# A change to a kernel

A Trainium2 kernel in raw Bass. Each change is traced through the code before it is run; then its result is given, and at the end why.

## The inputs

From the reference program:

~~~python
kernel_name = 'mk_gnn_resnorm_d1_gnn_r8_97a9ef'
~~~

The reference program's inputs, by name, type and shape:

~~~text
x: float32 [6250, 128]
src: int32 [206250]
dst: int32 [206250]
edge_type_6: int32 [206250]
node_type_3: int32 [6250]
L0_gnn_Wk: float32 [2, 3, 128, 128]
L0_gnn_Wq: float32 [2, 3, 128, 128]
L0_gnn_Wv: float32 [2, 3, 128, 128]
L0_gnn_Wa: float32 [2, 3, 128, 128]
L0_gnn_pri: float32 [2, 8, 6]
L0_gnn_Watt: float32 [2, 8, 6, 16, 16]
L0_gnn_Wmsg: float32 [2, 8, 6, 16, 16]
L0_gnn_skip: float32 [2, 3]
~~~

## The kernel

This version passes the check below. Parts that the changes do not touch are left out, as marked.

~~~python
from contextlib import ExitStack
import concourse.bass as bass
from concourse import mybir
ALU = mybir.AluOpType
ACT = mybir.ActivationFunctionType
F32 = mybir.dt.float32
BF16 = mybir.dt.bfloat16
I32 = mybir.dt.int32
X_AXIS = mybir.AxisListType.X
P = 128
N, D, H = 6250, 128, 8
HD = D // H
NT, ET, L = 3, 6, 2
E = 206250
EPS = 1e-5
BIG = 2.0 ** 100
TE = P
CT = P // H
QT = 4
NQ = CT // QT
NCH = -(-E // (TE * CT))
TILES = NCH * CT
NG = -(-TILES // P)
FULL = E // TE
REST = E - FULL * TE
GL = TILES - (NG - 1) * P
NPAD = 6400
NB = 256
NBLK = NPAD // NB
XT = -(-N // P)
XR = N - (XT - 1) * P
ROW = 2 * D
M_A, M_C, M_D, M_AM, M_CM, M_DM, M_W = 0, 129, 257, 385, 513, 641, 770
R_A, R_C, R_CR, R_AR, R_W = 0, 16, 32, 48, 128
STEPS = [
# ... lines 36 to 41 left out
K_DVE = len(STEPS)
FEW = ("max_left", "sum_left", "sum_pick", "sum_picked", "sum_first", "sum_all", "max_first", "sum_right_top")
PE_STEPS = ["max_rows", "max_cols", "sum_rows", "sum_cols", "weights_e", "factor_cols"]
K_PE = len(PE_STEPS)
ACT_STEPS = ["alpha", "exps", "weights_sb"]
K_ACT = len(ACT_STEPS)
class Chunk:
    def __init__(self, l, turn, k):
        self.l, self.turn, self.k = l, turn, k
        self.c = turn * 6 + k
# ... lines 52 to 55 left out
    def quarters(self, q):
        return self.all * NQ + (q + 1)
    def before(self, n):
        if isinstance(self.turn, int) and self.c < n:
            return None
        return Chunk(self.l, self.turn, self.k - n)
def wait(eng, sem, value):
    if not (isinstance(value, int) and value <= 0):
        eng.wait_ge(sem, value)
def over_chunks(eng, l, body):
    def step(turn, k):
        chunks = [Chunk(l, turn, n) for n in (k, k - 1, k - 2, k + 1)]
        if isinstance(turn, int):
# ... lines 69 to 79 left out
def hgt_kernel(nc, x, src, dst, etype, ntype, Wk, Wq, Wv, Wa, pri, Watt, Wmsg, skip, out):
    table = nc.dram_tensor("kv_table", [NPAD * ET, ROW], F32).ap()
    queries = nc.dram_tensor("queries", [NPAD, D], F32).ap()
    dst_pad = nc.dram_tensor("dst_pad", [TILES, TE], I32).ap()
    places = nc.dram_tensor("places", [TILES, TE], BF16).ap()
    edge_masks = nc.dram_tensor("edge_masks", [TILES, M_W], BF16).ap()
    tile_masks = nc.dram_tensor("tile_masks", [NCH, R_W], F32).ap()
    with ExitStack() as kept:
        def sb(name, shape, dt=F32, ctx=kept):
            return ctx.enter_context(nc.sbuf_tensor(name, shape, dt))
        def sem(name):
            return kept.enter_context(nc.semaphore(name))
        banks = [kept.enter_context(nc.psum_tensor(f"bank{i}", [P, 512], F32)) for i in range(8)]
        x_t = sb("x_t", [P, NPAD])
        acc = sb("acc", [P, NPAD])
        ntype_b = sb("ntype_b", [P, NPAD], BF16)
        windows = sb("windows", [1, TILES], I32)
        edge_ix = sb("edge_ix", [P, NCH, 2 * CT], I32)
        ident = sb("ident", [P, P])
# ... lines 99 to 111 left out
        node_sems["table_out"] = [sem(f"table_out_{i}") for i in range(2)]
        edge_sems = edge_semaphores(sem)
        out_sems = {n: sem(n) for n in (
            "wa_in", "neg_exp", "gates", "wa_scaled", "h_masked", "mixed", "x_new", "x_rows", "rows_t",
            "resid", "stats", "aggr", "root", "norm_step", "normed", "stored")}
        for l in range(L):
            tables(nc, l, node_sems, banks, x_t, acc, ntype_b, Wk, Wq, Wv, pri, Watt, Wmsg, table, queries)
            edges(nc, l, edge_sems, banks, acc, edge_ix, windows, ident, ramp, tile_sel, head_sel,
                  head_rep, head_exp, head_sum, lane, table, queries, places, edge_masks, tile_masks)
            node_out(nc, l, out_sems, banks, x_t, acc, ntype_b, ident, Wa, skip, x, out)
def prepare(nc, sb, sem, banks, x, src, dst, etype, ntype, x_t, ntype_b, edge_ix, windows, ident, ramp,
            tile_sel, head_sel, head_rep, head_exp, head_sum, lane, dst_pad, places, edge_masks, tile_masks):
    with ExitStack() as ctx:
# ... lines 125 to 155 left out
        def tiles_view(a, g0, g1):
            return a[g0 * P * TE:g1 * P * TE].rearrange("(g p e) -> p g e", p=P, e=TE)
        with nc.Block() as block:
            @block.sync
            def _(sp):
                sp.dma_start(x_in[:, 0:XT - 1, :], x[0:(XT - 1) * P, :].rearrange("(b p) f -> p b f", p=P)).then_inc(x_loaded, 16)
                sp.dma_start(x_in[0:XR, XT - 1, :], x[(XT - 1) * P:N, :]).then_inc(x_loaded, 16)
                sp.wait_ge(filled, 4)
                g = (NG - 1) * P
                for tile, a in ((dst_i, dst), (src_i, src), (et_i, etype)):
                    sp.dma_start(tile[:, 0:NG - 1, :], tiles_view(a, 0, NG - 1)).then_inc(edges_in, 16)
                    sp.dma_start(tile[0:FULL - g, NG - 1, :], a[g * TE:FULL * TE].rearrange("(p e) -> p e", e=TE)).then_inc(edges_in, 16)
                    sp.dma_start(tile[FULL - g:FULL - g + 1, NG - 1, 0:REST], a[FULL * TE:E].rearrange("(p e) -> p e", p=1)).then_inc(edges_in, 16)
                sp.dma_start(ntype_i[:, :], ntype.rearrange("(a n) -> a n", a=1).to_broadcast([P, N])).then_inc(ntype_in, 16)
                sp.wait_ge(edges_in, 16 * 9)
                sp.dma_start(dst_pad[0:g, :].rearrange("(g p) e -> p g e", p=P), dst_i[:, 0:NG - 1, :]).then_inc(dst_padded, 16)
                sp.dma_start(dst_pad[g:TILES, :], dst_i[0:GL, NG - 1, :]).then_inc(dst_padded, 16)
                sp.wait_ge(dst_padded, 32)
                with nc.allow_non_contiguous_dma(reason="one node of each tile, once"):
                    by_chunk = dst_pad.rearrange("(c t) e -> c t e", t=CT)
                    sp.dma_start(first_i[:, :], by_chunk[:, :, 0]).then_inc(ends_in, 16)
                    sp.dma_start(last_i[:, 1:CT + 1], by_chunk[:, :, TE - 1]).then_inc(ends_in, 16)
                    sp.dma_start(last_i[1:NCH, 0:1], by_chunk[0:NCH - 1, CT - 1:CT, TE - 1]).then_inc(ends_in, 16)
                    sp.dma_start(windows[0:1, :], dst_pad[:, 0:1].rearrange("t a -> a t")).then_inc(windows_in, 16)
                sp.wait_ge(prep, 15)
                sp.dma_start(edge_masks[0:g, :].rearrange("(g p) m -> p g m", p=P), masks[:, 0:NG - 1, :]).then_inc(masks_out, 16)
                sp.dma_start(edge_masks[g:TILES, :], masks[0:GL, NG - 1, :]).then_inc(masks_out, 16)
                sp.wait_ge(places_made, 1)
                sp.dma_start(places[0:g, :].rearrange("(g p) m -> p g m", p=P), rel_h[:, 0:NG - 1, :]).then_inc(masks_out, 16)
                sp.dma_start(places[g:TILES, :], rel_h[0:GL, NG - 1, :]).then_inc(masks_out, 16)
                sp.wait_ge(rows_made, 9)
                sp.dma_start(tile_masks[:, :], rowm[:, :]).then_inc(masks_out, 16)
                sp.wait_ge(masks_out, 80)
                sp.wait_ge(windows_in, 16)
            @block.gpsimd
            def _(pool):
# ... lines 192 to 194 left out
                pool.memset(last_i[:, :], -1).then_inc(filled, 1)
                pool.memset(ident[:, :], 0.0).then_inc(ident_step, 1)
                pool.memset(head_rep[:, :], 0.0).then_inc(ident_step, 1)
                pool.memset(head_exp[:, :], 0.0).then_inc(ident_step, 1)
# ... lines 199 to 262 left out
            def _(pe):
                pe.wait_ge(consts, 1)
                pe.wait_ge(x_loaded, 32)
                for g in range(NT_GROUPS):
                    if g >= 2:
                        pe.wait_ge(put, g - 1)
                    for k, b in enumerate(range(g * 4, min(g * 4 + 4, XT))):
                        n = P if b < XT - 1 else XR
                        last = nc.tensor.transpose(banks[g % 2][:, k * P:k * P + n], x_in[0:n, b, :], ident[0:n, 0:n])
                    last.then_inc(turned, 1)
                pe.wait_ge(prep, 3)
                for g in range(NG):
                    pe.wait_ge(put, NT_GROUPS + g - 1)
                    n = P if g < NG - 1 else GL
                    bank = banks[(NT_GROUPS + g) % 2]
                    nc.tensor.transpose(bank[:, 0:n], row_f[0:n, g, :], ident[0:n, 0:n])
                    nc.tensor.transpose(bank[:, P:P + n], rel_f[0:n, g, :], ident[0:n, 0:n]).then_inc(turned, 1)
            @block.scalar
            def _(act):
                a = nc.scalar
                for g in range(NT_GROUPS):
                    act.wait_ge(turned, g + 1)
                    n = min(N, (g + 1) * 4 * P) - g * 4 * P
                    a.activation(x_t[:, g * 4 * P:g * 4 * P + n], banks[g % 2][:, 0:n], ACT.Copy).then_inc(put, 1)
                for g in range(NG):
                    act.wait_ge(turned, NT_GROUPS + g + 1)
                    n = P if g < NG - 1 else GL
                    c0, c1 = g * P // CT, (g * P + n) // CT
                    bank = banks[(NT_GROUPS + g) % 2]
                    a.activation(edge_ix[:, c0:c1, 0:CT], bank[:, 0:n].rearrange("p (c t) -> p c t", t=CT), ACT.Copy)
                    a.activation(edge_ix[:, c0:c1, CT:2 * CT].bitcast(F32), bank[:, P:P + n].rearrange("p (c t) -> p c t", t=CT), ACT.Copy).then_inc(put, 1)
NT_GROUPS = -(-XT // 4)
def tables(nc, l, s, banks, x_t, acc, ntype_b, Wk, Wq, Wv, pri, Watt, Wmsg, table, queries):
    HALF = ET // 2 * D
    with ExitStack() as ctx:
        def sb(name, shape, dt=F32):
            return ctx.enter_context(nc.sbuf_tensor(f"tab_{name}_{l}", shape, dt))
# ... lines 300 to 302 left out
        masked = sb("masked", [P, NT, NB])
        kv_t = sb("kv_t", [P, 2, NB])
        q_rows = sb("q_rows", [P, 2, D])
        rows = sb("rows", [P, 2, ET, 2, D])
        kv_ps, q_ps, tab_ps = banks[0], banks[1], banks[2:6]
        loads = 3 + 1 + 2 * H
        def blocks(b):
            return l * NBLK + b
        with nc.Block() as block:
            @block.sync
            def _(sp):
                for w, a in ((wk, Wk), (wv, Wv), (wq, Wq)):
                    sp.dma_start(w[:, :, :], a[l].rearrange("t k n -> k t n")).then_inc(s["w_in"], 16)
                with nc.allow_non_contiguous_dma(reason="48 values"):
                    sp.dma_start(prior[:, :], pri[l].rearrange("h (a t) -> h a t", a=1).to_broadcast([H, HD, ET])).then_inc(s["w_in"], 16)
                sp.wait_ge(s["bd_zero"], l + 1)
                for i, a in ((0, Watt), (1, Wmsg)):
                    for h in range(H):
                        r = slice(h * HD, (h + 1) * HD)
                        sp.dma_start(bd[r, i, :, r], a[l, h].rearrange("t d o -> d t o")).then_inc(s["w_in"], 16)
                with sp.Fori(0, NBLK) as b:
                    for i in range(2):
                        if i == 0:
                            sp.wait_ge(s["q_sb"], (blocks(b) + 1))
                            sp.dma_start(queries[bass.ds(b * NB, NB), :].rearrange("(i p) f -> p i f", p=P), q_rows[:, :, :]).then_inc(s["query_out"], 16)
                        sp.wait_ge(s["evac_act"], blocks(b) * 4 + 2 * (i + 1))
                        sp.wait_ge(s["evac_dve"], blocks(b) * 4 + 2 * (i + 1))
                        sp.dma_start(table[bass.ds(b * (NB * ET) + i * (P * ET), P * ET), :].rearrange("(p t) f -> p (t f)", t=ET),
                                     rows[:, i, :, :, :].rearrange("p t k f -> p (t k f)")).then_inc(s["table_out"][i], 16)
                sp.wait_ge(s["query_out"], (l + 1) * NBLK * 16)
                for i in range(2):
                    sp.wait_ge(s["table_out"][i], (l + 1) * NBLK * 16)
            @block.gpsimd
            def _(pool):
                pool.memset(bd[:, :, :, :], 0.0).then_inc(s["bd_zero"], 1)
                pool.memset(acc[:, :], 0.0).then_inc(s["acc_zero"], 1)
            @block.vector
            def _(dve):
                v = nc.vector
                def mask(b):
                    for t in range(NT):
                        v.scalar_tensor_tensor(masked[:, t, :], ntype_b[:, bass.ds(b * NB, NB)], float(t), x_t[:, bass.ds(b * NB, NB)],
                                               ALU.is_equal, ALU.mult).then_inc(s["masked"], 1)
                def evac(b):
                    for i in range(2):
                        for hf in range(2):
                            dve.wait_ge(s["tables_mm"], blocks(b) * 8 + (i * 4 + 2 + hf + 1))
                            if hf == 0:
                                yield i
                            v.tensor_copy(rows[:, i, 3 * hf:3 * hf + 3, 1, :], tab_ps[2 + hf][:, 0:HALF].rearrange("p (t f) -> p t f", f=D)).then_inc(s["evac_dve"], 1)
                mask(0)
                dve.wait_ge(s["w_in"], 16 * loads * (l + 1))
                v.scalar_tensor_tensor(bd[:, 0, :, :], bd[:, 0, :, :], 1.0 / float(HD) ** 0.5, prior[:, :].unsqueeze(2).to_broadcast([P, ET, D]),
                                       ALU.mult, ALU.mult).then_inc(s["bd_scaled"], 1)
                def block_of(b, more, reuse):
                    if more:
                        dve.wait_ge(s["kvq_done"], (blocks(b) + 1))
                        mask(b + 1)
                    for i in evac(b):
                        if reuse:
                            dve.wait_ge(s["table_out"][i], (blocks(b) * 16))
                block_of(0, True, l > 0)
                with dve.Fori(1, NBLK - 1) as b:
                    block_of(b, True, True)
                block_of(NBLK - 1, False, True)
            @block.tensor
            def _(pe):
                t_ = nc.tensor
                pe.wait_ge(s["w_in"], 16 * loads * (l + 1))
                pe.wait_ge(s["bd_scaled"], l + 1)
                def block_of(b, reuse):
                    pe.wait_ge(s["masked"], (blocks(b) + 1) * NT)
                    if reuse:
                        pe.wait_ge(s["q_sb"], blocks(b))
                        pe.wait_ge(s["kv_sb"], blocks(b))
                    for i, w in enumerate((wk, wv)):
                        for t in range(NT):
                            last = t_.matmul(kv_ps[:, i * NB:(i + 1) * NB], w[:, t, :], masked[:, t, :], start=(t == 0), stop=(t == NT - 1))
                    last.then_inc(s["tables_kv"], 1)
                    for i in range(2):
                        for t in range(NT):
                            last = t_.matmul(q_ps[:, i * D:(i + 1) * D], masked[:, t, i * P:(i + 1) * P], wq[:, t, :], start=(t == 0), stop=(t == NT - 1))
                    last.then_inc(s["kvq_done"], 1)
                    pe.wait_ge(s["kv_sb"], (blocks(b) + 1))
                    for i in range(2):
                        for kv in range(2):
                            for hf in range(2):
                                if i == 1:
                                    pe.wait_ge(s["evac_dve" if kv else "evac_act"], blocks(b) * 4 + (hf + 1))
                                elif reuse:
                                    pe.wait_ge(s["evac_dve" if kv else "evac_act"], blocks(b) * 4 - 2 + (hf + 1))
                                t_.matmul(tab_ps[2 * kv + hf][:, 0:HALF], kv_t[:, kv, i * P:(i + 1) * P],
                                          bd[:, kv, 3 * hf:3 * hf + 3, :].rearrange("p t f -> p (t f)"), start=True, stop=True).then_inc(s["tables_mm"], 1)
                block_of(0, l > 0)
                with pe.Fori(1, NBLK) as b:
                    block_of(b, True)
            @block.scalar
            def _(act):
                a = nc.scalar
                def block_of(b, reuse):
                    act.wait_ge(s["tables_kv"], (blocks(b) + 1))
                    if reuse:
                        act.wait_ge(s["tables_mm"], blocks(b) * 8)
                    a.activation(kv_t[:, :, :], kv_ps[:, :].rearrange("p (k n) -> p k n", k=2), ACT.Copy).then_inc(s["kv_sb"], 1)
                    act.wait_ge(s["kvq_done"], (blocks(b) + 1))
                    if reuse:
                        act.wait_ge(s["query_out"], (blocks(b) * 16))
                    a.activation(q_rows[:, :, :], q_ps[:, 0:2 * D].rearrange("p (i f) -> p i f", i=2), ACT.Copy).then_inc(s["q_sb"], 1)
                    for i in range(2):
                        for hf in range(2):
                            act.wait_ge(s["tables_mm"], blocks(b) * 8 + (i * 4 + hf + 1))
                            if hf == 0 and reuse:
                                act.wait_ge(s["table_out"][i], (blocks(b) * 16))
                            a.activation(rows[:, i, 3 * hf:3 * hf + 3, 0, :], tab_ps[hf][:, 0:HALF].rearrange("p (t f) -> p t f", f=D), ACT.Copy).then_inc(s["evac_act"], 1)
                block_of(0, l > 0)
                with act.Fori(1, NBLK) as b:
                    block_of(b, True)
def edge_semaphores(sem):
    one = ["indexed", "onehot_dist", "onehot", "spread_dist", "spread_made", "q_spread", "q_spread_sb", "keys_t", "products",
           "scores", "messages",
           "summed", "added", "stat_steps", "pe_steps", "act_steps", "carry_init"]
    s = {n: sem(n) for n in one}
    for n in ("masks_in", "places_in"):
        s[n] = [sem(f"{n}_{p}") for p in range(2)]
    for n, ring in (("rows_in", 3), ("queries_in", 2)):
        s[n] = [[sem(f"{n}_{p}_{q}") for q in range(NQ)] for p in range(ring)]
    return s
def edges(nc, l, s, banks, acc, edge_ix, windows, ident, ramp, tile_sel, head_sel, head_rep, head_exp,
          head_sum, lane, table, queries, places, edge_masks, tile_masks):
    with ExitStack() as ctx:
        def sb(name, shape, dt=F32):
            return ctx.enter_context(nc.sbuf_tensor(f"edge_{name}_{l}", shape, dt))
# ... lines 435 to 469 left out
        K_ADD = CT + 1
# ... lines 471 to 476 left out
        with nc.Block() as block:
            @block.sync
            def _(sp):
                regs = [sp.alloc_register(f"sp_window_{l}_{k}") for k in range(QT)]
                def body(ch, prev, older, nxt):
                    if ch is None:
                        return
                    p, was = ch.par, ch.before(2)
                    if was:
                        sp.wait_ge(s["spread_made"], was.quarters(NQ - 1))
                    sp.dma_start(pl[p][:, :], places[bass.ds(ch.c * CT, CT), :].rearrange("(a t) e -> a (t e)", a=1).to_broadcast([P, CT * TE])).then_inc(s["places_in"][p], 16)
                    for q in range(NQ):
                        if was:
                            sp.wait_ge(s["q_spread"], was.quarters(q))
                        sp.load(regs, windows[0:1, bass.ds(ch.c * CT + q * QT, QT)])
                        for k in range(QT):
                            w = sp.snap(regs[k], min_val=0, max_val=N)
                            sp.dma_start(qw[p][:, q * QT + k, :], queries[bass.ds(w, TE), :]).then_inc(s["queries_in"][p][q], 16)
                    if was:
                        sp.wait_ge(s["stat_steps"], stat(was, STEPS[-1]))
                    sp.dma_start(em[p][:, :], edge_masks[bass.ds(ch.c * CT, CT), :].rearrange("t (a m) -> t a m", a=1).to_broadcast([CT, H, M_W])).then_inc(s["masks_in"][p], 16)
                    sp.dma_start(tm[p][:, :], tile_masks[bass.ds(ch.c, 1), :].to_broadcast([H, R_W])).then_inc(s["masks_in"][p], 16)
                over_chunks(sp, l, body)
            @block.gpsimd
            def _(pool):
                def index(ch):
                    was = ch.before(3)
                    if was:
                        pool.wait_ge(s["keys_t"], was.quarters(NQ - 1))
                    pool.tensor_copy(ix[ch.tri][:, :], edge_ix[:, bass.ds(ch.c, 1), 0:CT].rearrange("p a k -> p (a k)")).then_inc(s["indexed"], 1)
                def body(ch, prev, older, nxt):
                    if ch is None:
                        return
                    was = ch.before(3)
                    if not ch.before(1):
                        index(ch)
                    pool.wait_ge(s["indexed"], ch.all + 1)
                    pool.nop(nofuse=True)
                    for q in range(NQ):
                        if was:
                            pool.wait_ge(s["messages"], was.quarters(q))
                            pool.nop(nofuse=True)
                        for j in range(q * QT, (q + 1) * QT):
                            pool.indirect_dma_start(kv[ch.tri][:, j, :], None, table[:, :],
                                                    bass.IndirectOffsetOnAxis(ap=ix[ch.tri][:, j:j + 1], axis=0)).then_inc(s["rows_in"][ch.tri][q], 16)
                        if nxt and q == 1:
                            index(nxt)
                over_chunks(pool, l, body)
# ... lines 525 to 679 left out
            def _(dve):
# ... lines 681 to 711 left out
                def stats(ch, more):
                    m, t = em[ch.par], tm[ch.par]
                    W = wave
# ... lines 715 to 724 left out
                    dve.wait_ge(s["scores"], ch.quarters(NQ - 1))
                    v.tensor_tensor_scan(W["fwd"][:, :], fwd_a, scores_t(ch), -BIG, ALU.add, ALU.max).then_inc(s["stat_steps"], 1)
                    own("run_max_fwd")
                    v.tensor_tensor_scan(rev(W["run"]), rev(m, TE, M_A + 1), rev(W["fwd"]), -BIG, ALU.add, ALU.max).then_inc(s["stat_steps"], 1)
                    own("run_max")
                    v.tensor_tensor(ends[0][:, :, :], W["run"][:, 0:TE:TE - 1].unsqueeze(2).to_broadcast([P, 2, CT]),
                                    tile_sel[:, :].unsqueeze(1).to_broadcast([P, 2, CT]), ALU.mult).then_inc(s["stat_steps"], 1)
                    yield
                    dve.wait_ge(s["pe_steps"], pe_stat(ch, "max_rows"))
                    v.tensor_tensor_scan(state[0][:, 1:CT + 1], t[:, R_A:R_A + CT], rows_ps(ch, 0)[:, CT:2 * CT], state[0][:, 0:1], ALU.add, ALU.max).then_inc(s["stat_steps"], 1)
                    own("max_carry")
                    v.tensor_tensor(sides[0][:, 0, :], state[0][:, 0:CT], t[:, R_C:R_C + CT], ALU.add).then_inc(s["stat_steps"], 1)
                    v.tensor_tensor(right[0][:, :], t[:, R_CR:R_CR + CT], rows_ps(ch, 0)[:, 1:CT + 1], ALU.add).then_inc(s["stat_steps"], 1)
                    own("max_right_in")
                    v.tensor_tensor(right[0][:, :], right[0][:, :], state[0][:, 1:CT + 1], ALU.max).then_inc(s["stat_steps"], 1)
                    own("max_right_top")
                    v.tensor_tensor_scan(rev(sides[0][:, 1, :], CT), rev(t, CT, R_AR), rev(right[0], CT), -BIG, ALU.add, ALU.max).then_inc(s["stat_steps"], 1)
                    v.tensor_copy(state[0][:, 0:1], state[0][:, CT:CT + 1]).then_inc(s["stat_steps"], 1)
                    yield
                    dve.wait_ge(s["pe_steps"], pe_stat(ch, "max_cols"))
                    v.tensor_tensor(picked[0][:, :, :], cols_ps(ch, 0).rearrange("p (a t) -> p a t", a=2), tile_sel[:, :].unsqueeze(1).to_broadcast([P, 2, CT]), ALU.mult).then_inc(s["stat_steps"], 1)
                    own("max_pick")
                    v.tensor_reduce(cols[0][:, :], picked[0][:, :, :], X_AXIS, ALU.add).then_inc(s["stat_steps"], 1)
                    own("max_picked")
                    v.scalar_tensor_tensor(W["first"][:, :], m[:, M_C:M_C + TE], cols[0][:, 0:1], W["run"][:, :], ALU.add, ALU.max).then_inc(s["stat_steps"], 1)
                    own("max_first")
                    v.scalar_tensor_tensor(W["all"][:, :], m[:, M_D:M_D + TE], cols[0][:, 1:2], W["first"][:, :], ALU.add, ALU.max).then_inc(s["stat_steps"], 1)
                    own("max_all")
                    v.tensor_tensor(W["shift"][:, :], scores_t(ch), W["all"][:, :], ALU.subtract).then_inc(s["stat_steps"], 1)
                    v.tensor_tensor(alpha_arg[:, :], cols[0][0:H, 0:1], W["all"][0:H, 0:1], ALU.subtract).then_inc(s["stat_steps"], 1)
                    yield
                    dve.wait_ge(s["act_steps"], act_stat(ch, "exps"))
                    v.tensor_tensor_scan(W["fwd"][:, :], m[:, M_AM:M_AM + TE], W["ea"][:, :], 0.0, ALU.mult, ALU.add).then_inc(s["stat_steps"], 1)
                    own("run_sum_fwd")
                    v.tensor_tensor_scan(rev(W["run"]), rev(m, TE, M_A + 1), rev(W["fwd"]), 0.0, ALU.add, ALU.max).then_inc(s["stat_steps"], 1)
                    own("run_sum")
                    v.tensor_tensor(ends[1][:, :, :], W["run"][:, 0:TE:TE - 1].unsqueeze(2).to_broadcast([P, 2, CT]),
                                    tile_sel[:, :].unsqueeze(1).to_broadcast([P, 2, CT]), ALU.mult).then_inc(s["stat_steps"], 1)
                    v.tensor_tensor(state[1][:, 0:1], state[1][:, 0:1], alpha[:, :], ALU.mult).then_inc(s["stat_steps"], 1)
                    yield
                    dve.wait_ge(s["pe_steps"], pe_stat(ch, "sum_rows"))
                    own("sum_carry_in")
                    v.tensor_tensor_scan(state[1][:, 1:CT + 1], t[:, f + R_A:f + R_A + CT], rows_ps(ch, 1)[:, CT:2 * CT], state[1][:, 0:1], ALU.mult, ALU.add).then_inc(s["stat_steps"], 1)
                    own("sum_carry")
                    v.tensor_tensor(sides[1][:, 0, :], state[1][:, 0:CT], t[:, f + R_C:f + R_C + CT], ALU.mult).then_inc(s["stat_steps"], 1)
                    v.tensor_tensor(right[1][:, :], t[:, f + R_CR:f + R_CR + CT], rows_ps(ch, 1)[:, 1:CT + 1], ALU.mult).then_inc(s["stat_steps"], 1)
                    own("sum_right_in")
                    v.tensor_tensor(right[1][:, :], right[1][:, :], state[1][:, 1:CT + 1], ALU.add).then_inc(s["stat_steps"], 1)
                    own("sum_right_top")
                    v.tensor_tensor_scan(rev(sides[1][:, 1, :], CT), rev(t, CT, f + R_AR), rev(right[1], CT), 0.0, ALU.mult, ALU.max).then_inc(s["stat_steps"], 1)
                    yield
                    dve.wait_ge(s["pe_steps"], pe_stat(ch, "sum_cols"))
                    v.tensor_tensor(picked[1][:, :, :], cols_ps(ch, 1).rearrange("p (a t) -> p a t", a=2), tile_sel[:, :].unsqueeze(1).to_broadcast([P, 2, CT]), ALU.mult).then_inc(s["stat_steps"], 1)
                    own("sum_pick")
                    v.tensor_reduce(cols[1][:, :], picked[1][:, :, :], X_AXIS, ALU.add).then_inc(s["stat_steps"], 1)
                    own("sum_picked")
                    v.scalar_tensor_tensor(W["first"][:, :], m[:, M_CM:M_CM + TE], cols[1][:, 0:1], W["run"][:, :], ALU.mult, ALU.add).then_inc(s["stat_steps"], 1)
                    own("sum_first")
                    v.scalar_tensor_tensor(W["all"][:, :], m[:, M_DM:M_DM + TE], cols[1][:, 1:2], W["first"][:, :], ALU.mult, ALU.max).then_inc(s["stat_steps"], 1)
                    own("sum_all")
                    v.reciprocal(W["inv"][:, :], W["all"][:, :]).then_inc(s["stat_steps"], 1)
                    own("sum_inverse")
                    v.tensor_tensor(W["wts"][:, :], W["ea"][:, :], W["inv"][:, :], ALU.mult).then_inc(s["stat_steps"], 1)
                    v.tensor_tensor(factor[:, :], state[1][:, 0:1], W["inv"][0:H, 0:1], ALU.mult).then_inc(s["stat_steps"], 1)
                    own("acc_factor")
                    v.tensor_copy(state[1][:, 0:1], state[1][:, CT:CT + 1]).then_inc(s["carry_init"], 1)
# ... lines 791 to 812 left out
def node_out(nc, l, s, banks, x_t, acc, ntype_b, ident, Wa, skip, x, out):
    last_layer = l == L - 1
    with ExitStack() as ctx:
        def sb(name, shape, dt=F32):
            return ctx.enter_context(nc.sbuf_tensor(f"out_{name}_{l}", shape, dt))
# ... lines 818 to 822 left out
        w_h = sb("w_h", [P, NT, D])
        w_x = sb("w_x", [P, NT, D])
        masked = [sb(f"masked{i}", [P, 2 * NT, NB]) for i in range(2)]
        fresh = sb("fresh", [P, NB])
        rows = sb("x_rows", [P, D])
        resid = sb("resid", [P, D])
        stats = sb("stats", [P, 6])
        mv = sb("mv", [P, 2])
        eps = sb("eps", [P, 1])
        root = sb("root", [P, 1])
        inv = sb("inv", [P, 1])
        normed = sb("normed", [P, D])
        mix_ps, row_ps = banks[0:2], banks[2:4]
        used = NBLK if not last_layer else -(-N // NB)
        with nc.Block() as block:
            @block.sync
            def _(sp):
                sp.dma_start(wa[:, :, :], Wa[l].rearrange("t k n -> k t n")).then_inc(s["wa_in"], 16)
                sp.dma_start(gate_in[:, :], skip[l:l + 1, :].to_broadcast([P, NT])).then_inc(s["wa_in"], 16)
                if last_layer:
                    def tile(i, n):
                        sp.wait_ge(s["resid"], i)
                        sp.dma_start(rows[0:n, :], x[bass.ds(i * P, n), :]).then_inc(s["x_rows"], 16)
                        sp.wait_ge(s["normed"], i + 1)
                        sp.dma_start(out[bass.ds(i * P, n), :], normed[0:n, :]).then_inc(s["stored"], 16)
                    sp.dma_start(rows[:, :], x[0:P, :]).then_inc(s["x_rows"], 16)
                    sp.wait_ge(s["normed"], 1)
                    sp.dma_start(out[0:P, :], normed[:, :]).then_inc(s["stored"], 16)
                    with sp.Fori(1, XT - 1) as i:
                        tile(i, P)
                    tile(XT - 1, XR)
                    sp.wait_ge(s["stored"], 16 * XT)
            @block.vector
            def _(dve):
                v = nc.vector
                v.memset(eps[:, :], EPS).then_inc(s["gates"], 1)
                g = l * 4 + 1
                dve.wait_ge(s["neg_exp"], l + 1)
                v.tensor_scalar(gate_exp[:, :], gate_exp[:, :], 1.0, None, ALU.add).then_inc(s["gates"], 1)
                dve.wait_ge(s["gates"], g + 1)
                v.reciprocal(gate[:, :], gate_exp[:, :]).then_inc(s["gates"], 1)
                dve.wait_ge(s["gates"], g + 2)
                v.tensor_scalar(rest[:, :], gate[:, :], -1.0, 1.0, ALU.mult, ALU.add).then_inc(s["gates"], 1)
                dve.wait_ge(s["gates"], g + 3)
                for t in range(NT):
                    v.tensor_scalar(w_h[:, t, :], wa[:, t, :], gate[:, t:t + 1], None, ALU.mult).then_inc(s["wa_scaled"], 1)
                    v.tensor_scalar(w_x[:, t, :], ident[:, :], rest[:, t:t + 1], None, ALU.mult).then_inc(s["wa_scaled"], 1)
                def mask(b, i):
                    for k, of in enumerate((acc, x_t)):
                        for t in range(NT):
                            v.scalar_tensor_tensor(masked[i][:, k * NT + t, :], ntype_b[:, bass.ds(b * NB, NB)], float(t), of[:, bass.ds(b * NB, NB)],
                                                   ALU.is_equal, ALU.mult).then_inc(s["h_masked"], 1)
                def norm(i, k, n):
                    st = s["norm_step"]
                    dve.wait_ge(s["x_rows"], (i + 1) * 16)
                    dve.wait_ge(s["rows_t"], (i + 1))
                    wait(dve, s["normed"], i)
                    v.tensor_tensor(resid[0:n, :], rows[0:n, :], row_ps[k][0:n, 0:D], ALU.add).then_inc(s["resid"], 1)
                    dve.wait_ge(s["resid"], (i + 1))
                    v.bn_stats(stats[0:n, :], resid[0:n, :]).then_inc(st, 1)
                    dve.wait_ge(st, i * 3 + 1)
                    dve.nop(nofuse=True)
                    v.bn_aggr(mv[0:n, :], stats[0:n, :]).then_inc(st, 1)
                    dve.wait_ge(s["root"], (i + 1))
                    v.reciprocal(inv[0:n, :], root[0:n, :]).then_inc(st, 1)
                    dve.wait_ge(st, i * 3 + 3)
                    if not (isinstance(i, int) and i == 0):
                        dve.wait_ge(s["stored"], i * 16)
                    v.tensor_scalar(normed[0:n, :], resid[0:n, :], mv[0:n, 0:1], inv[0:n, 0:1], ALU.subtract, ALU.mult).then_inc(s["normed"], 1)
                if not last_layer:
                    mask(0, 0)
                    with dve.Fori(0, (NBLK - 1) // 2) as b:
                        dve.wait_ge(s["mixed"], b * 2 + 1)
                        mask(b * 2 + 1, 1)
                        dve.wait_ge(s["mixed"], b * 2 + 2)
                        mask(b * 2 + 2, 0)
                else:
                    m0 = NBLK
                    mask(0, 0)
                    with dve.Fori(0, (NBLK - 1) // 2) as b:
                        for i in range(2):
                            dve.wait_ge(s["mixed"], b * 2 + (m0 + i + 1))
                            mask(b * 2 + (i + 1), 1 - i)
                            for k in range(2):
                                norm(b * 4 + (i * 2 + k), k, P)
                    norm(XT - 1, 0, XR)
            @block.scalar
            def _(act):
                a = nc.scalar
                act.wait_ge(s["wa_in"], 32 * (l + 1))
                a.activation(gate_exp[:, :], gate_in[:, :], ACT.Exp, scale=-1.0).then_inc(s["neg_exp"], 1)
                def block_of(b, i, full=True):
                    act.wait_ge(s["mixed"], b + (l * NBLK + 1))
                    if not last_layer:
                        a.activation(x_t[:, bass.ds(b * NB, NB)], mix_ps[i][:, 0:NB], ACT.Copy).then_inc(s["x_new"], 1)
                        return
                    if not (isinstance(b, int) and b == 0):
                        act.wait_ge(s["rows_t"], b * 2)
                    a.activation(fresh[:, :], mix_ps[i][:, 0:NB], ACT.Copy).then_inc(s["x_new"], 1)
                    for k in range(2 if full else 1):
                        t = b * 2 + k
                        n = P if full else XR
                        act.wait_ge(s["norm_step"], t * 3 + 2)
                        a.activation(root[0:n, :], mv[0:n, 1:2], ACT.Sqrt, bias=eps[0:n, 0:1]).then_inc(s["root"], 1)
                block_of(0, 0)
                with act.Fori(0, (NBLK - 3) // 2) as b:
                    block_of(b * 2 + 1, 1)
                    block_of(b * 2 + 2, 0)
                block_of(NBLK - 2, 1)
                block_of(NBLK - 1, 0, False)
            @block.tensor
            def _(pe):
                t_ = nc.tensor
                pe.wait_ge(s["wa_scaled"], 2 * NT * (l + 1))
                def block_of(b, i, full=True):
                    pe.wait_ge(s["h_masked"], b * (2 * NT) + (l * NBLK + 1) * 2 * NT)
                    if not (isinstance(b, int) and b < 2 and l == 0):
                        pe.wait_ge(s["x_new"], b + (l * NBLK - 1))
                    for k in range(2 * NT):
                        w = w_h[:, k, :] if k < NT else w_x[:, k - NT, :]
                        last = t_.matmul(mix_ps[i][:, 0:NB], w, masked[i][:, k, :], start=(k == 0), stop=(k == 2 * NT - 1))
                    last.then_inc(s["mixed"], 1)
                    if last_layer:
                        pe.wait_ge(s["x_new"], b + (l * NBLK + 1))
                        if not (isinstance(b, int) and b == 0):
                            pe.wait_ge(s["resid"], b * 2)
                        for k in range(2 if full else 1):
                            n = P if full else XR
                            t_.transpose(row_ps[k][0:n, 0:D], fresh[:, k * P:k * P + n], ident[:, :]).then_inc(s["rows_t"], 1)
                block_of(0, 0)
                with pe.Fori(0, (NBLK - 3) // 2) as b:
                    block_of(b * 2 + 1, 1)
                    block_of(b * 2 + 2, 0)
                block_of(NBLK - 2, 1)
                block_of(NBLK - 1, 0, False)
_INS = ["x", "src", "dst", "edge_type_6", "node_type_3", "L0_gnn_Wk", "L0_gnn_Wq", "L0_gnn_Wv", "L0_gnn_Wa",
        "L0_gnn_pri", "L0_gnn_Watt", "L0_gnn_Wmsg", "L0_gnn_skip"]
def kernel(**inputs):
    import numpy as _np
    import concourse.bacc as _bacc
    from concourse import mybir as _mybir
    from concourse.bass_utils import run_bass_kernel_spmd as _run
    nc = _bacc.Bacc("TRN2", target_bir_lowering=False, num_devices=1)
    arrays, args = {}, []
    for name in _INS:
        a = _np.ascontiguousarray(inputs[name])
        arrays[f"in_{name}"] = a
        args.append(nc.dram_tensor(f"in_{name}", a.shape, _mybir.dt.from_np(a.dtype), kind="ExternalInput").ap())
    result = nc.dram_tensor("out_x", (N, D), _mybir.dt.float32, kind="ExternalOutput").ap()
    hgt_kernel(nc, *args, result)
    r = _run(nc, [arrays], core_ids=[0])
    return r.results[0]["out_x"]
~~~

## The check

Each version is built for the chip and then run in the instruction-level simulator with its race detector on. The run must end, and the outputs must be finite and agree with the reference within bounds. A version can fail by a data race, a semaphore race, a deadlock, NaN or inf, wrong values, a read of memory that it has not written, or a refusal by the build. The simulator fills memory that was never written with NaN and refuses most reads of bytes that still belong to an earlier tile.

## Change 1, to the kernel above

~~~diff
--- before.py
+++ after.py
@@ -112,8 +112,8 @@
         node_sems["table_out"] = [sem(f"table_out_{i}") for i in range(2)]
         edge_sems = edge_semaphores(sem)
         out_sems = {n: sem(n) for n in (
-            "wa_in", "neg_exp", "gates", "wa_scaled", "h_masked", "mixed", "x_new", "x_rows", "rows_t",
-            "resid", "stats", "aggr", "root", "norm_step", "normed", "stored")}
+            "wa_in", "neg_exp", "gates", "wa_scaled", "cols_masked", "mixed", "x_new", "x_rows", "rows_t",
+            "resid", "eps", "stats", "aggr", "root", "inverse", "normed", "stored")}
         for l in range(L):
             tables(nc, l, node_sems, banks, x_t, acc, ntype_b, Wk, Wq, Wv, pri, Watt, Wmsg, table, queries)
             edges(nc, l, edge_sems, banks, acc, edge_ix, windows, ident, ramp, tile_sel, head_sel,
@@ -823,40 +823,42 @@
         w_h = sb("w_h", [P, NT, D])
         w_x = sb("w_x", [P, NT, D])
         masked = [sb(f"masked{i}", [P, 2 * NT, NB]) for i in range(2)]
-        fresh = sb("fresh", [P, NB])
-        rows = sb("x_rows", [P, D])
-        resid = sb("resid", [P, D])
-        stats = sb("stats", [P, 6])
-        mv = sb("mv", [P, 2])
-        eps = sb("eps", [P, 1])
-        root = sb("root", [P, 1])
-        inv = sb("inv", [P, 1])
-        normed = sb("normed", [P, D])
         mix_ps, row_ps = banks[0:2], banks[2:4]
-        used = NBLK if not last_layer else -(-N // NB)
+        if last_layer:
+            fresh = [sb(f"fresh{i}", [P, NB]) for i in range(2)]
+            rows = sb("x_rows", [P, XT * D])
+            eps = sb("eps", [P, 1])
+            resid = [sb(f"resid{i}", [P, 2, D]) for i in range(2)]
+            stats = [sb(f"stats{i}", [P, 2, 6]) for i in range(2)]
+            mv = [sb(f"mv{i}", [P, 2, 2]) for i in range(2)]
+            root = [sb(f"root{i}", [P, 2]) for i in range(2)]
+            inv = [sb(f"inv{i}", [P, 2]) for i in range(2)]
+            normed = [sb(f"normed{i}", [P, 2, D]) for i in range(2)]
+        def mixed(b):
+            return b + (l * NBLK + 1)
         with nc.Block() as block:
             @block.sync
             def _(sp):
                 sp.dma_start(wa[:, :, :], Wa[l].rearrange("t k n -> k t n")).then_inc(s["wa_in"], 16)
                 sp.dma_start(gate_in[:, :], skip[l:l + 1, :].to_broadcast([P, NT])).then_inc(s["wa_in"], 16)
                 if last_layer:
-                    def tile(i, n):
-                        sp.wait_ge(s["resid"], i)
-                        sp.dma_start(rows[0:n, :], x[bass.ds(i * P, n), :]).then_inc(s["x_rows"], 16)
-                        sp.wait_ge(s["normed"], i + 1)
-                        sp.dma_start(out[bass.ds(i * P, n), :], normed[0:n, :]).then_inc(s["stored"], 16)
-                    sp.dma_start(rows[:, :], x[0:P, :]).then_inc(s["x_rows"], 16)
-                    sp.wait_ge(s["normed"], 1)
-                    sp.dma_start(out[0:P, :], normed[:, :]).then_inc(s["stored"], 16)
-                    with sp.Fori(1, XT - 1) as i:
-                        tile(i, P)
-                    tile(XT - 1, XR)
-                    sp.wait_ge(s["stored"], 16 * XT)
+                    by_tile = rows[:, :].rearrange("p (t f) -> p t f", f=D)
+                    full = XT - 1
+                    sp.dma_start(by_tile[:, 0:full, :], x[0:full * P, :].rearrange("(t p) f -> p t f", p=P)).then_inc(s["x_rows"], 16)
+                    sp.dma_start(by_tile[0:XR, full, :], x[full * P:N, :]).then_inc(s["x_rows"], 16)
+                    def store(b, i):
+                        sp.wait_ge(s["normed"], b + 1)
+                        sp.dma_start(out[bass.ds(b * NB, NB), :].rearrange("(t p) f -> p t f", p=P), normed[i][:, :, :]).then_inc(s["stored"], 16)
+                    with sp.Fori(0, NBLK // 2) as b:
+                        for i in range(2):
+                            store(b * 2 + i, i)
+                    sp.wait_ge(s["normed"], NBLK)
+                    sp.dma_start(out[full * P:N, :], normed[0][0:XR, 0, :]).then_inc(s["stored"], 16)
+                    sp.wait_ge(s["stored"], 16 * NBLK)
             @block.vector
             def _(dve):
                 v = nc.vector
-                v.memset(eps[:, :], EPS).then_inc(s["gates"], 1)
-                g = l * 4 + 1
+                g = l * 3
                 dve.wait_ge(s["neg_exp"], l + 1)
                 v.tensor_scalar(gate_exp[:, :], gate_exp[:, :], 1.0, None, ALU.add).then_inc(s["gates"], 1)
                 dve.wait_ge(s["gates"], g + 1)
@@ -868,93 +870,126 @@
                     v.tensor_scalar(w_h[:, t, :], wa[:, t, :], gate[:, t:t + 1], None, ALU.mult).then_inc(s["wa_scaled"], 1)
                     v.tensor_scalar(w_x[:, t, :], ident[:, :], rest[:, t:t + 1], None, ALU.mult).then_inc(s["wa_scaled"], 1)
                 def mask(b, i):
-                    for k, of in enumerate((acc, x_t)):
+                    if not (isinstance(b, int) and b < 2):
+                        dve.wait_ge(s["mixed"], mixed(b - 2))
+                    for k, of in enumerate((x_t, acc)):
                         for t in range(NT):
-                            v.scalar_tensor_tensor(masked[i][:, k * NT + t, :], ntype_b[:, bass.ds(b * NB, NB)], float(t), of[:, bass.ds(b * NB, NB)],
-                                                   ALU.is_equal, ALU.mult).then_inc(s["h_masked"], 1)
-                def norm(i, k, n):
-                    st = s["norm_step"]
-                    dve.wait_ge(s["x_rows"], (i + 1) * 16)
-                    dve.wait_ge(s["rows_t"], (i + 1))
-                    wait(dve, s["normed"], i)
-                    v.tensor_tensor(resid[0:n, :], rows[0:n, :], row_ps[k][0:n, 0:D], ALU.add).then_inc(s["resid"], 1)
-                    dve.wait_ge(s["resid"], (i + 1))
-                    v.bn_stats(stats[0:n, :], resid[0:n, :]).then_inc(st, 1)
-                    dve.wait_ge(st, i * 3 + 1)
+                            last = v.scalar_tensor_tensor(masked[i][:, k * NT + t, :], ntype_b[:, bass.ds(b * NB, NB)], float(t), of[:, bass.ds(b * NB, NB)],
+                                                          ALU.is_equal, ALU.mult)
+                    last.then_inc(s["cols_masked"], 1)
+                def residual(b, i, full=True):
+                    n, tiles = (P, 2) if full else (XR, 1)
+                    dve.wait_ge(s["rows_t"], b + 1)
+                    if not (isinstance(b, int) and b < 2):
+                        dve.wait_ge(s["normed"], b - 1)
+                    v.tensor_tensor(resid[i][0:n, 0:tiles, :], rows[0:n, bass.ds(b * NB, tiles * D)].rearrange("p (t f) -> p t f", f=D),
+                                    row_ps[i][0:n, 0:tiles * D].rearrange("p (t f) -> p t f", f=D), ALU.add).then_inc(s["resid"], 1)
+                    dve.wait_ge(s["resid"], b + 1)
                     dve.nop(nofuse=True)
-                    v.bn_aggr(mv[0:n, :], stats[0:n, :]).then_inc(st, 1)
-                    dve.wait_ge(s["root"], (i + 1))
-                    v.reciprocal(inv[0:n, :], root[0:n, :]).then_inc(st, 1)
-                    dve.wait_ge(st, i * 3 + 3)
-                    if not (isinstance(i, int) and i == 0):
-                        dve.wait_ge(s["stored"], i * 16)
-                    v.tensor_scalar(normed[0:n, :], resid[0:n, :], mv[0:n, 0:1], inv[0:n, 0:1], ALU.subtract, ALU.mult).then_inc(s["normed"], 1)
-                if not last_layer:
-                    mask(0, 0)
-                    with dve.Fori(0, (NBLK - 1) // 2) as b:
-                        dve.wait_ge(s["mixed"], b * 2 + 1)
-                        mask(b * 2 + 1, 1)
-                        dve.wait_ge(s["mixed"], b * 2 + 2)
-                        mask(b * 2 + 2, 0)
-                else:
-                    m0 = NBLK
-                    mask(0, 0)
-                    with dve.Fori(0, (NBLK - 1) // 2) as b:
-                        for i in range(2):
-                            dve.wait_ge(s["mixed"], b * 2 + (m0 + i + 1))
-                            mask(b * 2 + (i + 1), 1 - i)
-                            for k in range(2):
-                                norm(b * 4 + (i * 2 + k), k, P)
-                    norm(XT - 1, 0, XR)
+                    for k in range(tiles):
+                        v.bn_stats(stats[i][0:n, k, :], resid[i][0:n, k, :]).then_inc(s["stats"], 1)
+                    for k in range(tiles):
+                        dve.wait_ge(s["stats"], b * 2 + (k + 1))
+                        dve.nop(nofuse=True)
+                        v.bn_aggr(mv[i][0:n, k, :], stats[i][0:n, k, :]).then_inc(s["aggr"], 1)
+                def norm(b, i, full=True):
+                    n, tiles = (P, 2) if full else (XR, 1)
+                    dve.wait_ge(s["root"], b + 1)
+                    v.reciprocal(inv[i][0:n, 0:tiles], root[i][0:n, 0:tiles]).then_inc(s["inverse"], 1)
+                    dve.wait_ge(s["inverse"], b + 1)
+                    if not (isinstance(b, int) and b < 2):
+                        dve.wait_ge(s["stored"], b * 16 - 16)
+                    for k in range(tiles):
+                        last = v.tensor_scalar(normed[i][0:n, k, :], resid[i][0:n, k, :], mv[i][0:n, k, 0:1], inv[i][0:n, k:k + 1],
+                                               ALU.subtract, ALU.mult)
+                    last.then_inc(s["normed"], 1)
+                if last_layer:
+                    v.memset(eps[:, :], EPS).then_inc(s["eps"], 1)
+                    dve.wait_ge(s["x_rows"], 32)
+                for b in range(4):
+                    mask(b, b % 2)
+                    if last_layer and b >= 2:
+                        residual(b - 2, b % 2)
+                    if last_layer and b >= 3:
+                        norm(b - 3, 1 - b % 2)
+                with dve.Fori(2, NBLK // 2) as b:
+                    for i in range(2):
+                        mask(b * 2 + i, i)
+                        if last_layer:
+                            residual(b * 2 + (i - 2), i)
+                            norm(b * 2 + (i - 3), 1 - i)
+                mask(NBLK - 1, 0)
+                if last_layer:
+                    for b in range(NBLK - 3, NBLK):
+                        residual(b, b % 2, b < NBLK - 1)
+                        norm(b - 1, 1 - b % 2)
+                    norm(NBLK - 1, 0, False)
             @block.scalar
             def _(act):
                 a = nc.scalar
                 act.wait_ge(s["wa_in"], 32 * (l + 1))
                 a.activation(gate_exp[:, :], gate_in[:, :], ACT.Exp, scale=-1.0).then_inc(s["neg_exp"], 1)
-                def block_of(b, i, full=True):
-                    act.wait_ge(s["mixed"], b + (l * NBLK + 1))
+                def block_of(b, i):
+                    act.wait_ge(s["mixed"], mixed(b))
                     if not last_layer:
                         a.activation(x_t[:, bass.ds(b * NB, NB)], mix_ps[i][:, 0:NB], ACT.Copy).then_inc(s["x_new"], 1)
                         return
-                    if not (isinstance(b, int) and b == 0):
-                        act.wait_ge(s["rows_t"], b * 2)
-                    a.activation(fresh[:, :], mix_ps[i][:, 0:NB], ACT.Copy).then_inc(s["x_new"], 1)
-                    for k in range(2 if full else 1):
-                        t = b * 2 + k
-                        n = P if full else XR
-                        act.wait_ge(s["norm_step"], t * 3 + 2)
-                        a.activation(root[0:n, :], mv[0:n, 1:2], ACT.Sqrt, bias=eps[0:n, 0:1]).then_inc(s["root"], 1)
-                block_of(0, 0)
-                with act.Fori(0, (NBLK - 3) // 2) as b:
-                    block_of(b * 2 + 1, 1)
-                    block_of(b * 2 + 2, 0)
-                block_of(NBLK - 2, 1)
-                block_of(NBLK - 1, 0, False)
+                    if not (isinstance(b, int) and b < 2):
+                        act.wait_ge(s["rows_t"], b - 1)
+                    a.activation(fresh[i][:, :], mix_ps[i][:, 0:NB], ACT.Copy).then_inc(s["x_new"], 1)
+                def deviation(b, i, full=True):
+                    n, tiles = (P, 2) if full else (XR, 1)
+                    if not last_layer:
+                        return
+                    act.wait_ge(s["aggr"], b * 2 + tiles)
+                    if not (isinstance(b, int) and b < 2):
+                        act.wait_ge(s["inverse"], b - 1)
+                    a.activation(root[i][0:n, 0:tiles], mv[i][0:n, 0:tiles, 1:2].rearrange("p t a -> p (t a)"), ACT.Sqrt, bias=eps[0:n, 0:1]).then_inc(s["root"], 1)
+                if last_layer:
+                    act.wait_ge(s["eps"], 1)
+                for b in range(4):
+                    block_of(b, b % 2)
+                    if b >= 2:
+                        deviation(b - 2, b % 2)
+                with act.Fori(2, NBLK // 2) as b:
+                    for i in range(2):
+                        block_of(b * 2 + i, i)
+                        deviation(b * 2 + (i - 2), i)
+                block_of(NBLK - 1, 0)
+                for b in range(NBLK - 3, NBLK):
+                    deviation(b, b % 2, b < NBLK - 1)
             @block.tensor
             def _(pe):
                 t_ = nc.tensor
                 pe.wait_ge(s["wa_scaled"], 2 * NT * (l + 1))
-                def block_of(b, i, full=True):
-                    pe.wait_ge(s["h_masked"], b * (2 * NT) + (l * NBLK + 1) * 2 * NT)
-                    if not (isinstance(b, int) and b < 2 and l == 0):
-                        pe.wait_ge(s["x_new"], b + (l * NBLK - 1))
+                def mix(b, i):
+                    if not (isinstance(b, int) and b < 2):
+                        pe.wait_ge(s["x_new"], mixed(b - 2))
+                    pe.wait_ge(s["cols_masked"], mixed(b))
                     for k in range(2 * NT):
-                        w = w_h[:, k, :] if k < NT else w_x[:, k - NT, :]
+                        w = w_x[:, k, :] if k < NT else w_h[:, k - NT, :]
                         last = t_.matmul(mix_ps[i][:, 0:NB], w, masked[i][:, k, :], start=(k == 0), stop=(k == 2 * NT - 1))
                     last.then_inc(s["mixed"], 1)
-                    if last_layer:
-                        pe.wait_ge(s["x_new"], b + (l * NBLK + 1))
-                        if not (isinstance(b, int) and b == 0):
-                            pe.wait_ge(s["resid"], b * 2)
-                        for k in range(2 if full else 1):
-                            n = P if full else XR
-                            t_.transpose(row_ps[k][0:n, 0:D], fresh[:, k * P:k * P + n], ident[:, :]).then_inc(s["rows_t"], 1)
-                block_of(0, 0)
-                with pe.Fori(0, (NBLK - 3) // 2) as b:
-                    block_of(b * 2 + 1, 1)
-                    block_of(b * 2 + 2, 0)
-                block_of(NBLK - 2, 1)
-                block_of(NBLK - 1, 0, False)
+                def turn(b, i, full=True):
+                    if not last_layer:
+                        return
+                    pe.wait_ge(s["x_new"], mixed(b))
+                    if not (isinstance(b, int) and b < 2):
+                        pe.wait_ge(s["resid"], b - 1)
+                    n = P if full else XR
+                    for k in range(2 if full else 1):
+                        last = t_.transpose(row_ps[i][0:n, k * D:(k + 1) * D], fresh[i][:, k * P:k * P + n], ident[:, :])
+                    last.then_inc(s["rows_t"], 1)
+                mix(0, 0)
+                mix(1, 1)
+                turn(0, 0)
+                mix(2, 0)
+                turn(1, 1)
+                with pe.Fori(1, NBLK // 2) as b:
+                    for i in range(2):
+                        mix(b * 2 + (i + 1), 1 - i)
+                        turn(b * 2 + i, i)
+                turn(NBLK - 1, 0, False)
 _INS = ["x", "src", "dst", "edge_type_6", "node_type_3", "L0_gnn_Wk", "L0_gnn_Wq", "L0_gnn_Wv", "L0_gnn_Wa",
         "L0_gnn_pri", "L0_gnn_Watt", "L0_gnn_Wmsg", "L0_gnn_skip"]
 def kernel(**inputs):
~~~

### Trace

1. The hunks in order.
   - Semaphore names: `h_masked` and `norm_step` go; `cols_masked`, `eps` and `inverse` come; `aggr` and `stats` are now used.
   - Buffers: `fresh`, `resid`, `stats`, `mv`, `root`, `inv`, `normed` become pairs in the last layer only; `rows` holds all of `x`; `mixed(b)` is a helper.
   - SP: two loads into `rows`, then one store per block of 256 rows on `s["stored"]`.
   - DVE: `g = l * 3`; `mask` has its own wait and one increment; `norm` splits into `residual` and `norm`, skewed.
   - ACT: `block_of` and `deviation` are skewed by two blocks.
   - PE: `mix` and `turn` are skewed; `w_x` and `x_t` now come first. Banks 0-1 and 2-3 serve `mix_ps` and `row_ps` as before.

2. Constants: NPAD 6400, NB 256, so NBLK = 25; XT = 49, XR = 106, full = 48. `gates` gains three increments per layer (add, reciprocal, rest), as the `eps` memset left it. With `g = 3l`, the waits g+1, g+2, g+3 match. Closed.

3. Loop coverage.
   - DVE masks 0-3, then `Fori(2, 12)` gives 4..23, then 24.
   - Residuals 0,1; loop 2..21; tail 22,23,24. Norms 0; loop 1..20; tail 21,22,23,24.
   - ACT blocks 0-3, 4..23, 24; deviations 0,1, 2..21, 22-24.
   - PE mixes 0,1,2; loop 3..24; turns 0,1, 2..23, 24.
   - Parity: `mix(b * 2 + (i + 1), 1 - i)` gives 3 on bank 1 and 4 on bank 0. `norm(b * 2 + (i - 3), 1 - i)` gives 1 on slot 1. Each block runs once on its own slot.

4. Can the weight order be swapped? `mask` fills slots 0-2 from `x_t` and 3-5 from `acc`; `mix` takes `w_x` for k < 3 and `w_h` after. The pairs match.

5. Does one increment on the last of six masks cover all? ScalarE and VectorE are strict FIFO, by the Trainium skill's page on PSUM, and a later start waits for the earlier pipeline to drain. `mix(b)` waits `mixed(b)` = b + 25l + 1 on `cols_masked`, one per block. Reuse: `mask(b)` waits for mix b-2, the last reader of that slot. This order is closed by `dve.wait_ge(s["mixed"], mixed(b - 2))`.

6. Does `x_t` get overwritten early in layer 0? ACT writes block b after `mixed(b)`, which follows all of `mask(b)`. No.

7. PSUM reuse. `mix(b)` waits x_new for block b-2, so `mix_ps[i]` has been read. `turn(b)` waits `resid >= b-1`, so block b-2 has been added. `row_ps[i]` uses 256 fp32 columns, 1 KiB of a 2 KiB bank. `fresh[i]` is rewritten only after `rows_t >= b-1`, which turn b-2 raises. In layer 1, x_new stands at 25 before; `mix(2)` waits 26, block 0's increment. Closed.

8. Deadlock by hand.
   - DVE: mask0, mask1, mask2 (mixed 0), residual0 (turn0), mask3 (mixed 1), residual1 (turn1), norm0 (root 1).
   - PE: mix0, mix1, turn0 needs x_new 0, mix2 needs mask2, turn1.
   - ACT: block0, block1, block2 needs rows_t 1, deviation0 needs aggr 2. All are supplied.
   - Middle: mask4 needs mix2; residual2 needs turn2 after mix3, whose mask3 is done; norm1 needs deviation1 after block3. mix4 needs mask4, already passed.
   - Tail: residual24 needs turn24; norm24 needs deviation24 with aggr 48 + 1 = 49. The increments total 49. No cycle appears.

9. DVE statistics. `stats` waits b*2 + k + 1; counts run 2 per block, 49 at the end. `resid[i]`, `mv[i]` and `inv[i]` are reused after `normed >= b-1`, set by the last `tensor_scalar` of block b-2. `root[i]` is reused after `inverse >= b-1`. Each pair has its line.

10. Shapes and first writes. `rows` is 49*128 = 6272 columns; residual24 reads 6144..6271 on 106 partitions, the second load's bytes, after `x_rows >= 32`. That 32 is the sum of both loads, so nothing partial passes. `eps` is set before ACT's wait for 1. The last transpose reads `fresh[0][:, 0:106]` into 106 partitions by 128. Stores 0..23 cover rows 0..6143 and the last one rows 6144..6249. Growth is about 25 KiB for `rows` plus pairs; the kept tensors and masks come to far below the limit.

11. Stores: what guards `normed[i]`? SP does `sp.wait_ge(s["normed"], b + 1)` and then a DMA with `.then_inc(s["stored"], 16)`, without waiting for the preceding store. DVE's `norm(b)` waits `dve.wait_ge(s["stored"], b * 16 - 16)`.
    - b = 2: wait 16, meant as store 0 done reading `normed[0]`.
    - norm1 comes before norm2 on DVE and raises `normed` to 2, so SP may issue store 1 while store 0 is in flight.
    - Both raise the same semaphore. The value 16 can be made of, say, 10 from store 0 and 6 from store 1.

12. Does anything order store 1 after store 0's completion? SP's only wait between them is on `normed`. `norm(1)` has b < 2, statically in the loop it is the expression `b * 2 + (i - 3)`, so it does wait: with b = 1 the value is 0, which is met at once. Hence store 1 needs nothing of store 0.
    - Middle: norm10 waits 144, stores 0..8; store 9 may be out already, since norm9 needs only stores 0..7 (128). Stores 8 and 9 overlap.
    - Last: norm24 waits 368, stores 0..22, with store 23 in flight.

13. Could one queue's order close it? The Trainium skill's page on DMA says completion is not FIFO per issuing engine, and that with two DMAs in flight on one semaphore such a wait can pass early; it asks for one semaphore per in-flight slot. The old code had one `normed` and waited for the whole `stored` count before each rewrite, so one store was out at a time. `table_out` in `tables` has one semaphore per slot for the same two-slot pattern. Here `stored` has one for two slots, so the wait can be met by different increments, and the rewrite of `normed[i]` against the DMA's read is unordered as a consequence.

14. Other DMA waits: the final `stored >= 400` is the sum of 25 stores, so it is safe. `wa_in` is waited in full per layer.

15. Forecast: arithmetic, coverage and shapes hold, and no deadlock shows. The fault is the wait on `stored` in `norm`, which two unordered stores can meet from block 2 onward in the last layer. A race detector should report it as a semaphore race at that wait; the data race on `normed` is only its consequence.

Verdict before the run: it fails with a semaphore race (chance of passing: 10 in 100).

### Result

The version failed with a semaphore race.

~~~text
SemaphoreRace: DVE (I-19202) waits for semaphore $188 stored >= 16, which can be met by SP (I-18989) (incremented it to 16) and also by SP (I-18999) (incremented it to 32): on hardware the wait may pass after either.
~~~

## Trying a fix

Steps 11 to 13 found it: the DVE wait `stored >= 16` is `norm(2)`'s. SP's I-18989 and I-18999, reaching 16 and 32, are the stores of blocks 0 and 1. Each `normed` slot needs its own completion count, waited for by `norm` and at the end.

~~~diff
--- before.py
+++ after.py
@@ -114,5 +114,6 @@
         out_sems = {n: sem(n) for n in (
             "wa_in", "neg_exp", "gates", "wa_scaled", "cols_masked", "mixed", "x_new", "x_rows", "rows_t",
-            "resid", "eps", "stats", "aggr", "root", "inverse", "normed", "stored")}
+            "resid", "eps", "stats", "aggr", "root", "inverse", "normed")}
+        out_sems["stored"] = [sem(f"stored_{i}") for i in range(2)]
         for l in range(L):
             tables(nc, l, node_sems, banks, x_t, acc, ntype_b, Wk, Wq, Wv, pri, Watt, Wmsg, table, queries)
@@ -849,11 +850,12 @@
                     def store(b, i):
                         sp.wait_ge(s["normed"], b + 1)
-                        sp.dma_start(out[bass.ds(b * NB, NB), :].rearrange("(t p) f -> p t f", p=P), normed[i][:, :, :]).then_inc(s["stored"], 16)
+                        sp.dma_start(out[bass.ds(b * NB, NB), :].rearrange("(t p) f -> p t f", p=P), normed[i][:, :, :]).then_inc(s["stored"][i], 16)
                     with sp.Fori(0, NBLK // 2) as b:
                         for i in range(2):
                             store(b * 2 + i, i)
                     sp.wait_ge(s["normed"], NBLK)
-                    sp.dma_start(out[full * P:N, :], normed[0][0:XR, 0, :]).then_inc(s["stored"], 16)
-                    sp.wait_ge(s["stored"], 16 * NBLK)
+                    sp.dma_start(out[full * P:N, :], normed[0][0:XR, 0, :]).then_inc(s["stored"][0], 16)
+                    sp.wait_ge(s["stored"][0], 16 * (NBLK // 2 + 1))
+                    sp.wait_ge(s["stored"][1], 16 * (NBLK // 2))
             @block.vector
             def _(dve):
@@ -899,5 +901,5 @@
                     dve.wait_ge(s["inverse"], b + 1)
                     if not (isinstance(b, int) and b < 2):
-                        dve.wait_ge(s["stored"], b * 16 - 16)
+                        dve.wait_ge(s["stored"][i], b * 8 - i * 8)
                     for k in range(tiles):
                         last = v.tensor_scalar(normed[i][0:n, k, :], resid[i][0:n, k, :], mv[i][0:n, k, 0:1], inv[i][0:n, k:k + 1],
~~~

Block b on slot i has (b - i) / 2 earlier stores, so `b * 8 - i * 8` counts exactly those: 16 for block 2, 0 for block 1, 192 for block 24. The next store on a slot waits for `normed`, raised only after that wait. The ends are 13 * 16 = 208 and 12 * 16 = 192. The patch adds one semaphore. What remains is mainly the risk of a second fault hidden in the skewed loops, where a recount found none. Chance of passing: 90 in 100.

The patched version passed the check.

The run confirms that one count per slot removes the race report and that no second fault follows in the simulator; the patched version was not run on a chip. It cures the fault: two stores may still be in flight, one per slot, and the change loses nothing. `table_out` already has one semaphore per slot, and no other printed place needs mending. The hunks were run together, so the final waits of 208 and 192 are not proven on their own.

## Why change 1 failed

The deciding rule comes from the Trainium skill's DMA page: completion is not FIFO per issuing engine, and two DMAs in flight on one semaphore can fill each other's count.

A chip could be harmed (not run): DVE may overwrite `normed[0]` while store 0 still reads it, putting wrong rows in `out`. The first kernel waited for `i * 16`, every earlier store, before its single `normed` was rewritten.

The trace in hindsight. The trace's forecast was right. Steps 11 to 13 decided it, and the recounts 128, 144, 368 and 400 hold.

Step 5 is too wide: "a later start waits for the earlier pipeline to drain". The Trainium skill's VectorE page says an instruction that is not held starts earlier; the FIFO queue, not that drain, is what the step had.

Step 10 says "far below the limit" without a sum, and some tensors are left out; that was a guess. The patched version keeps those buffers and passes, so the space doubt is settled. Its skewed loops and block order are also unchanged, which settles the deadlock doubt for the simulator.

To carry over. When a change double-buffers what a DMA reads or writes, check whether a second DMA can be issued before the first completes; if so, a wait for the first one's count on a semaphore that both raise can be met in part by the second.
